# A change to a kernel

A Trainium2 kernel in raw Bass. Each change is traced through the code before it is run; then its result is given, and at the end why.

## The inputs

From the reference program:

~~~python
kernel_name = 'mk_xattn_seq_d1_seqx_r4_6362f5'
~~~

The reference program's inputs, by name, type and shape:

~~~text
x: float32 [16, 112, 320]
ctx_768: float32 [16, 375, 192]
L0_xattn_n1_g: float32 [320]
L0_xattn_n1_b: float32 [320]
L0_xattn_q1: float32 [320, 320]
L0_xattn_k1: float32 [320, 320]
L0_xattn_v1: float32 [320, 320]
L0_xattn_o1_w: float32 [320, 320]
L0_xattn_o1_b: float32 [320]
L0_xattn_n2_g: float32 [320]
L0_xattn_n2_b: float32 [320]
L0_xattn_q2: float32 [320, 320]
L0_xattn_k2: float32 [192, 320]
L0_xattn_v2: float32 [192, 320]
L0_xattn_o2_w: float32 [320, 320]
L0_xattn_o2_b: float32 [320]
L0_xattn_n3_g: float32 [320]
L0_xattn_n3_b: float32 [320]
L0_xattn_ff_w1: float32 [320, 2560]
L0_xattn_ff_b1: float32 [2560]
L0_xattn_ff_w2: float32 [1280, 320]
L0_xattn_ff_b2: float32 [320]
~~~

## The kernel

This version passes the check below. Parts that the changes do not touch are left out, as marked.

~~~python
from contextlib import ExitStack
import concourse.bass as bass
from concourse import mybir
ALU = mybir.AluOpType
ACT = mybir.ActivationFunctionType
AX = mybir.AxisListType
F32 = mybir.dt.float32
F32R = mybir.dt.float32r
BF16 = mybir.dt.bfloat16
B, N, D = 16, 112, 320
H, DH = 20, 16
CTX, J = 192, 375
JP = J + 1
F = 4 * D
PAIRS = B // 2
T = 2 * N
HG = H // 4
JT, JW = 3, J // 3
KT = 3
FT = F // 128
STACK = 6 * DH
# ... lines 22 to 33 left out
    def __init__(self, ctx, nc, name, per, lead=1):
        self.sem = ctx.enter_context(nc.semaphore(name))
        self.per, self.lead = per, lead
    def at(self, p, k):
        if isinstance(p, tuple):
            p, offset = p
            k += offset * self.per
        return p * self.per + (k + self.lead)
# ... lines 42 to 53 left out
        for kind, names, p0, count in parts:
# ... lines 55 to 57 left out
    def number(self, at, name, every=1):
# ... lines 59 to 70 left out
    def wait_used(self, eng, at, name):
        u = self.used[self.slot(at, name)]
        eng.wait_ge(u.sem, self.number(at, name, len(self.banks)) + (1 + u.lead))
# ... lines 74 to 77 left out
def build(nc, x, ctx_t, q1, k1, v1, o1, q2, k2, v2, o2, w1, w2, ln_cols, b1_cols, bias_rows, ident, out):
    top = ExitStack()
    with top:
# ... lines 81 to 86 left out
        x1_scr = dram("x1_scr", [B, N, D], F32)
        def sbt(ctx, name, shape, dt=F32):
            return ctx.enter_context(nc.sbuf_tensor(name, shape, dt))
        ps = top.enter_context(nc.psum_tensor("ps", [128, 8, 512], F32))
# ... lines 91 to 93 left out
        brow = sbt(top, "brow", [N, 3, D])
# ... lines 95 to 153 left out
        def ln_scale(dve, L, n, p, s, src, batches):
            dve.wait_ge(n.rstd_done.sem, n.rstd_done.at(p, s + 1))
            for b in batches:
                ins = dve.tensor_scalar(L.z[:, b, 0:D], src[:, b, :], n.mv[:, b, 0:1], n.rstd[:, b:b + 1],
                                        ALU.subtract, ALU.mult)
            ins.then_inc(n.z_done.sem, 1)
        def ln_rstd(pool, n, p, s, batches):
            c = slice(batches[0], batches[-1] + 1)
            pool.wait_ge(n.aggr_done.sem, n.aggr_done.at(p, s + 1))
            pool.tensor_tensor(n.ve[:, c], n.mv[:, c, 1], epsc[:, c], ALU.add).then_inc(n.var_done.sem, 1)
            pool.wait_ge(n.var_done.sem, n.var_done.at(p, s + 1))
            pool.tensor_tensor(n.rstd[:, c], n.ve[:, c], neghalf[:, c], ALU.pow).then_inc(n.rstd_done.sem, 1)
# ... lines 166 to 202 left out
        def part_first(act, L, p, at, u, use, rows, cols, stored):
            L.dense.wait_ready(act, at, use)
            st = L.stored[u % len(L.stored)]
            act.wait_ge(st.sem, st.at(p, stored))
            act.copy(L.parts[u % len(L.stored)][0:rows, 0, 0:cols], ps[0:rows, L.dense.bank(at, use), 0:cols])\
               .then_inc(L.part0.sem, 1)
        def part_second(act, L, p, at, u, use, rows, cols, stored):
            L.dense.wait_used(act, at, use)
            act.copy(L.parts[u % len(L.stored)][0:rows, 1, 0:cols], L.rest[u % len(L.stored)][0:rows, 0:cols])\
               .then_inc(L.part1.sem, 1)
# ... lines 213 to 372 left out
        def common(ctx, tag, dense_parts, parts_per, slots, slot_stores, maxima, banks, tiles, part_cols):
            L = Loop()
            L.signals = []
            def sig(name, per, lead=1):
                s = Signal(ctx, nc, f"{tag}_{name}", per, lead)
                L.signals.append(s)
                return s
# ... lines 380 to 412 left out
            L.exp_done = sig("exp_done", 2 * HG * tiles, 2)
# ... lines 414 to 419 stand in the diff
            L.xb = sbt(ctx, tag + "_xb", [N, 2, D])
# ... lines 421 to 437 left out
        def begin(eng, L):
            for s in L.signals:
                eng.sem_inc(s.sem, s.lead)
# ... lines 441 to 450 stand in the diff
        wqo = sbt(top, "wqo", [128, 5, 2 * D])
        raw_first = overlay("raw_first", (0, 1))
        wf1 = sbt(top, "wf1", [128, 5, 2 * F])
# ... lines 454 to 465 stand in the diff
            wqk = sbt(ctx, "wqk", [128, 5, 2 * D])
# ... lines 467 to 469 left out
            chunks = [("d", [(q1, 0, D), (k1, D, D)], wqk, 0, 2 * D),
# ... lines 471 to 475 left out
            FIRST, REST = range(3), range(3, len(chunks))
            W = Weights()
# ... lines 478 to 481 left out
            ks = sbt(ctx, "a_ks", [STACK + 2, H, T], BF16)
# ... lines 483 to 487 left out
            ks_ones = Signal(ctx, nc, "ks_ones", 0, 0)
# ... lines 489 to 494 left out
            units_qk = [(u, f"qk{u}", 128, 2 * T if u < 2 else T, 0) for u in range(3)]
            units_k2 = [[(3 + 3 * b + m, f"c{b}k{m}", min(128, D - 128 * m), JP, 48 * (b + 1)) for m in range(KT)]
                        for b in range(2)]
# ... lines 498 to 504 stand in the diff
                            d = d.rearrange("p a b c -> p (a b c)" if len(dst.shape) == 4 else "p a b -> p (a b)")
                        sp.dma_start(d, src).then_inc(const_loaded.sem, 16)
# ... lines 507 to 509 left out
                    def store_qk(s, row):
# ... lines 511 to 565 stand in the diff
                @block.tensor
                def _(pe):
                    def stage_norm(s, at):
                        ln_turn(pe, L, ln1, s, at, ("h0", "h1"))
                    def stage_qk(s, at, i):
                        if i == 0:
                            pe.wait_ge(ln1.h_lo.sem, ln1.h_lo.at(s, 1))
                        blocks = ([(0, 128), (128, 128)], [(256, 128), (384, 128)], [(512, 128)])[i]
                        cols_product(pe, L, at, f"qk{i}", L.hT, wqk, blocks, PASSES_D)
                    def stage_v(at, b):
                        rows_product(pe, L, at, f"v{b}", L.hT, b * N, N, wvo, 0, PASSES_D)
                    def context(p, at, b, i):
# ... lines 578 to 583 left out
                    def group_max(p, g):
                        b, hg = divmod(g, HG)
                        pe.wait_ge(L.max_used.sem, L.max_used.at(p, g - len(L.max_banks) + 1))
                        for hh in range(4):
                            t = slice(b * N, b * N + N)
                            mm = pe.matmul(ps[0:N, L.max_banks[g % len(L.max_banks)], hh * N:hh * N + N], L.qs[0:STACK, 4 * hg + hh, t],
                                           ks[0:STACK, 4 * hg + hh, t], start=True, stop=True)
# ... lines 591 to 597 stand in the diff
                        stage_qk(0, ("pro", 0), i)
                    pe.wait_ge(W.lo.sem, 2)
                    for b in range(2):
                        stage_v(("pro", 0), b)
# ... lines 602 to 625 stand in the diff
# ... lines 626 to 633 left out
# ... lines 634 to 658 stand in the diff
                            L.dense.release(ins, at, f"c{b}v{jt}")
# ... lines 660 to 665 left out
# ... lines 666 to 699 stand in the diff
# ... lines 700 to 702 left out
# ... lines 703 to 722 stand in the diff
                    ln_stats(dve, L, ln1, 0, 0, L.x, range(2))
# ... lines 724 to 770 stand in the diff
# ... lines 771 to 775 left out
                    def context_lo(p, b):
                        pool.wait_ge(ctx_hi.sem, ctx_hi.at(p, b + 1))
                        pool.tensor_tensor(r32(ctxT[:, 1, :]), ctxr[:, 0, :], ctxT[:, 0, :], ALU.subtract)
                        pool.tensor_tensor(r32(ctxT[0:64, 3, :]), ctxr[0:64, 1, :], ctxT[0:64, 2, :], ALU.subtract)\
# ... lines 780 to 809 stand in the diff
                       2, 2, 48, 2 * H, ((4, 5, 0, 1), (4, 5), (6, 7)), JT, 2 * T)
            ln2, ln3 = L.norm(1, 1), L.norm(2, 2)
            BK_ACC = 2
            h3T = sbt(ctx, "h3T", [128, 6, T])
            x3b = sbt(ctx, "x3b", [N, 2, D])
# ... lines 815 to 818 left out
            kc = [sbt(ctx, f"kc{b}", [STACK + 2, H, JP], BF16) for b in range(2)]
            vc = [sbt(ctx, f"vcc{b}", [JW, JT, H * VW]) for b in range(2)]
            ones_done = Signal(ctx, nc, "ones_done", 0, 0)
            x3b_done = L.sig("x3b_done", 1)
# ... lines 823 to 832 left out
            FIRST_HEADS, HEADS, EARLY = 10, 5, 6
            def heads_before(i):
                return range(FIRST_HEADS + HEADS * (i - 1), FIRST_HEADS + HEADS * i) if i else range(FIRST_HEADS)
# ... lines 836 to 842 left out
            with nc.Block() as block:
                @block.sync
                def _(sp):
                    def load_keys(b, row):
                        load_stack(sp, kc[b], K_PARTS, [k2_scr[bass.ds(row, 1), c] for c in range(3)], k_loaded[b].sem)
                    def load_values(b, row):
                        sp.dma_start(vc[b][:].rearrange("p t c -> p (t c)"),
                                     v2_scr[bass.ds(row, 1)].rearrange("a p c -> p (a c)")).then_inc(v_loaded[b].sem, 16)
# ... lines 851 to 853 left out
                    def load_q(s, row):
                        for st in L.stored:
                            sp.wait_ge(st.sem, st.at(s, 48))
                        load_stack(sp, L.qs, Q_PARTS, [q2_scr[bass.ds(row, 1), c] for c in range(3)], q_loaded.sem)
# ... lines 858 to 864 stand in the diff
                    store_q(0, 0)
# ... lines 866 to 873 stand in the diff
# ... lines 874 to 877 left out
                            sp.wait_ge(L.st_ready.sem, L.st_ready.at(p, 2 * HG * JT))
                            load_q((p, 1), p + 1)
# ... lines 880 to 885 stand in the diff
                    store_out(PAIRS - 1, B - 2)
                    sp.wait_ge(out_stored.sem, out_stored.at(PAIRS, 0))
                @block.tensor
                def _(pe):
                    def head_max(p, heads):
                        for m in heads:
                            b, h = divmod(m, H)
                            pe.wait_ge(L.max_used.sem, L.max_used.at(p, m - len(L.max_banks) + 1))
                            pe.matmul(ps[0:N, L.max_banks[m % len(L.max_banks)], 0:J], L.qs[0:STACK, h, b * N:b * N + N],
                                      kc[b][0:STACK, h, 0:J], start=True, stop=True).then_inc(L.max_ready.sem, 1)
                    def feed_up(at, i):
# ... lines 897 to 912 left out
                    def feed(q, at, i):
                        feed_up(at, i)
                        if i >= 2:
                            feed_down(q, i - 2)
                    def stage_norm(s, at):
                        ln_turn(pe, L, ln2, s, at, ("h0", "h1"))
                    def stage_q(s, at, i):
                        if i == 0:
                            pe.wait_ge(ln2.h_lo.sem, ln2.h_lo.at(s, 1))
                        cols_product(pe, L, at, f"q{i}", L.hT, wqo, [[(0, 128), (128, 128)], [(256, 64)]][i], PASSES_D)
# ... lines 923 to 952 stand in the diff
# ... lines 953 to 959 left out
                            if g:
# ... lines 961 to 979 stand in the diff
# ... lines 980 to 982 left out
                def _(act):
                    def gelu(q, at, i):
# ... lines 985 to 989 left out
                    def upper(q, at, i):
                        L.dense.wait_used(act, at, f"f{i}")
                        act.wait_ge(acc_ready.sem, acc_ready.at(q, i + 1 - UR))
                        act.copy(r32(uT[:, i % UR, 0, :]), uf[:, i % 2, :]).then_inc(u_hi.sem, 1)
                    def feed(q, at, i):
                        gelu(q, at, i)
                        if i:
                            upper(q, at, i - 1)
                    ln_hi(act, L, ln2, ("pro", 0), ("h0", "h1"), L.hT)
                    parts_act(act, L, 0, ("pro", 0), units_q)
# ... lines 1000 to 1012 stand in the diff
# ... lines 1013 to 1018 left out
                            if g:
# ... lines 1020 to 1041 stand in the diff
                        ins = dve.scalar_tensor_tensor(out=uf[:, i % 2, :], in0=ps[:, L.dense.bank(at, f"f{i}"), 0:T],
                                                       scalar=b1c[:, i:i + 1], in1=gl[:, i % 2, :], op0=ALU.add, op1=ALU.mult)
                        L.dense.release(ins, at, f"f{i}")
                    def add_out(q):
                        dve.wait_ge(acc_ready.sem, acc_ready.at(q, FT))
                        dve.wait_ge(x3b_done.sem, x3b_done.at(q, 1))
                        for b in range(2):
                            dve.tensor_tensor(x3b[:, b], ps[0:N, BK_ACC + b, 0:D], x3b[:, b], ALU.add).then_inc(acc_used.sem, 1)
                    def head_max(p, heads):
                        for m in heads:
                            max_dve(dve, L, p, m, 1, m // H, m % H, J)
                    dve.wait_ge(L.x_loaded.sem, L.x_loaded.at(0, 16))
# ... lines 1054 to 1057 left out
                    def body(p, at, fed, stage):
                        q = before(p)
# ... lines 1060 to 1079 stand in the diff
                        if stage:
# ... lines 1081 to 1084 left out
                        dve.wait_ge(x3b_done.sem, x3b_done.at(p, 0))
                        tail_add(dve, L, p, 0, at)
                        L.dense.wait_used(dve, at, "o0")
# ... lines 1088 to 1113 stand in the diff
                            pool.tensor_tensor(r32(uT[:, i % UR, 1, :]), uf[:, i % 2, :], uT[:, i % UR, 0, :],
                                               ALU.subtract).then_inc(u_lo.sem, 1)
# ... lines 1116 to 1144 stand in the diff
    import concourse.bacc as bacc
# ... lines 1146 to 1167 left out
~~~

## The check

Each version is built for the chip and then run in the instruction-level simulator with its race detector on. The run must end, and the outputs must be finite and agree with the reference within bounds. A version can fail by a data race, a semaphore race, a deadlock, NaN or inf, wrong values, a read of memory that it has not written, or a refusal by the build. The simulator fills memory that was never written with NaN and refuses most reads of bytes that still belong to an earlier tile.

## Change 1, to the kernel above

~~~diff
--- before.py
+++ after.py
@@ -414,6 +414,7 @@
             L.pv_done = sig("pv_done", 2 * HG, 2)
             L.ot_done = sig("ot_done", 2 * HG, 2)
             L.x_loaded = sig("x_loaded", 16)
+            L.xb_loaded = sig("xb_loaded", 16)
             L.xb_done = sig("xb_done", 1)
             L.tick = sbt(ctx, tag + "_tick", [1, 2])
             L.x = sbt(ctx, tag + "_x", [N, 2, D])
@@ -441,10 +442,15 @@
             eng.memset(ps[:, L.pv_banks[0]:L.pv_banks[1] + 1, 0:N], 0.0)
             eng.memset(L.z[:], 0.0)
             eng.memset(L.nm[:], 0.0)
-        def bias_add(pool, L, p, row, before):
-            if before:
-                L.dense.wait_used(pool, *before)
-            pool.tensor_tensor(L.xb[:], L.x[:], brow[:, row:row + 1, :].broadcast_to([N, 2, D]), ALU.add).then_inc(L.xb_done.sem, 1)
+        def load_x(sp, L, n, before, src):
+            if before is not None:
+                sp.wait_ge(n.z_done.sem, n.z_done.at(before, 1))
+            sp.dma_start(L.x[:], src.rearrange("b n d -> n b d")).then_inc(L.x_loaded.sem, 16)
+        def load_xb(sp, L, src):
+            sp.dma_start(L.xb[:], src.rearrange("b n d -> n b d")).then_inc(L.xb_loaded.sem, 16)
+        def bias_add(pool, L, p, row):
+            pool.wait_ge(L.xb_loaded.sem, L.xb_loaded.at(p, 16))
+            pool.tensor_tensor(L.xb[:], L.xb[:], brow[:, row:row + 1, :].broadcast_to([N, 2, D]), ALU.add).then_inc(L.xb_done.sem, 1)
         def overlay(name, names):
             with ExitStack() as ctx:
                 return [sbt(ctx, f"{name}{i}", [128, 3, 2 * D]) for i in names]
@@ -454,12 +460,11 @@
         wf2 = sbt(top, "wf2", [128, FT, 2, D])
         with ExitStack() as ctx:
             CONTEXT = [[f"c{b}{kind}{m}" for kind in "kv" for m in range(3)] for b in range(2)]
-            BODY = ["c1k0", "c1k1", "c1k2", "h0", "h1", "c1v0", "c1v1", "c1v2", "nm", "qk0", "qk1", "qk2",
-                    "t0a", "t0b", "v0", "t0c", "o0", "t1a", "t1b", "v1", "c0k0", "t1c", "c0k1", "o1", "c0k2",
-                    "c0v0", "c0v1", "c0v2"]
-            STAGE = ["h0", "h1", "qk0", "qk1", "qk2", "v0", "v1"] + CONTEXT[0]
-            L = common(ctx, "a", [("pro", STAGE, 0, 1), ("loop", BODY, 0, PAIRS - 1),
-                                  ("last", [n for n in BODY if n not in STAGE], PAIRS - 1, 1)],
+            BODY = ["h0", "h1", "c1k2", "c1v0", "c1v1", "c1v2", "qk0", "qk1", "qk2", "nm", "c0k0", "c0k1", "c0k2", "c0v0",
+                    "c0v1", "c0v2", "t0a", "t0b", "v0", "t0c", "o0", "t1a", "t1b", "v1", "c1k0", "t1c", "c1k1", "o1"]
+            STAGE = ["h0", "h1", "qk0", "qk1", "qk2", "v0", "v1"] + CONTEXT[0] + CONTEXT[1][0:2]
+            L = common(ctx, "a", [("pro", STAGE, 0, 1), ("loop", BODY, 0, PAIRS - 2),
+                                  ("late", BODY, PAIRS - 2, 1), ("last", [n for n in BODY if n not in STAGE], PAIRS - 1, 1)],
                        9, 3, 16 * 9, 2 * HG, ((2, 3, 0, 1), (2, 3), (4, 5, 6, 7)), 1, 2 * T)
             ln1 = L.norm(0, 1)
             raw_rest = overlay("raw_rest", (0,))
@@ -498,7 +503,7 @@
             with nc.Block() as block:
                 @block.sync
                 def _(sp):
-                    sp.dma_start(L.x[:], x[0:2].rearrange("b n d -> n b d")).then_inc(L.x_loaded.sem, 16)
+                    load_x(sp, L, ln1, None, x[0:2])
                     for dst, src in ((eye, ident), (lnc, ln_cols), (b1c, b1_cols), (brow, bias_rows)):
                         d = dst[:]
                         if len(dst.shape) > 2:
@@ -511,55 +516,66 @@
                         for u, tiles, r0 in ((0, 2, 0), (1, 2, 256), (2, 1, 512)):
                             store_parts(sp, L, s, u, 128, tiles, T,
                                         [qk_scr[bass.ds(row, 1), c, r0:r0 + 128 * tiles] for c in range(3)])
-                    def load_stacks(s, row):
+                    def wait_stored(s, count):
                         for st in L.stored:
-                            sp.wait_ge(st.sem, st.at(s, 48))
+                            sp.wait_ge(st.sem, st.at(s, count))
+                    def load_stacks(row):
                         load_stack(sp, L.qs, Q_PARTS, [qk_scr[bass.ds(row, 1), c, 0:D] for c in range(3)], stack_loaded.sem)
                         load_stack(sp, ks, K_PARTS, [qk_scr[bass.ds(row, 1), c, D:2 * D] for c in range(3)], stack_loaded.sem)
                     load_weights(sp, W, chunks, FIRST)
                     sp.wait_ge(init_done.sem, 1)
                     load_ctx(ctx_t[0:1])
-                    store_qk(0, 0)
-                    load_stacks(0, 0)
+                    load_x(sp, L, ln1, 0, x[2:4])
+                    load_xb(sp, L, x[0:2])
                     sp.wait_ge(ctx_lo.sem, ctx_lo.at(0, 1))
                     load_ctx(ctx_t[1:2])
-                    def store_keys(s, b, row):
-                        for m in range(KT):
+                    def store_keys(s, b, tiles, row):
+                        for m in tiles:
                             store_parts(sp, L, s, 3 + 3 * b + m, min(128, D - 128 * m), 1, JP,
                                         [k2_scr[bass.ds(row, 1), c, 128 * m:min(D, 128 * m + 128)] for c in range(3)])
                     def store_values(at, b, row):
                         L.dense.wait_used(sp, at, f"c{b}v2")
                         sp.dma_start(v2_scr[bass.ds(row, 1)].rearrange("a p c -> p (a c)"),
                                      vc[:, b].rearrange("p t c -> p (t c)")).then_inc(vc_stored[b].sem, 16)
-                    store_keys(0, 0, 0)
+                    store_qk(0, 0)
+                    wait_stored(0, 48)
+                    load_stacks(0)
+                    store_keys(0, 0, range(3), 0)
                     store_values(("pro", 0), 0, 0)
+                    store_keys(0, 1, range(2), 1)
                     def body(p, at):
-                        last = at[0] == "last"
-                        if not last:
-                            sp.wait_ge(L.xb_done.sem, L.xb_done.at(p, 1))
-                            sp.dma_start(L.x[:], x[bass.ds(2 * p + 2, 2)].rearrange("b n d -> n b d")).then_inc(L.x_loaded.sem, 16)
+                        stage = at[0] != "last"
+                        if stage:
                             sp.wait_ge(ctx_lo.sem, ctx_lo.at(p, 2))
                             load_ctx(ctx_t[bass.ds(2 * p + 2, 1)])
                         else:
                             load_weights(sp, W, chunks, REST[:1])
-                        store_keys(p, 1, 2 * p + 1)
+                        store_keys(p, 1, range(2, 3), 2 * p + 1)
                         store_values(at, 1, 2 * p + 1)
+                        if at[0] == "loop":
+                            load_x(sp, L, ln1, (p, 1), x[bass.ds(2 * p + 4, 2)])
+                        if not stage:
+                            load_weights(sp, W, chunks, REST[1:3])
                         negmax_send(sp, L, at, "nm", range(2))
-                        if last:
-                            load_weights(sp, W, chunks, REST[1:])
-                        else:
-                            store_qk((p, 1), p + 1)
+                        if stage:
                             sp.wait_ge(ctx_lo.sem, ctx_lo.at((p, 1), 1))
                             load_ctx(ctx_t[bass.ds(2 * p + 3, 1)])
+                            store_qk((p, 1), p + 1)
+                            store_keys((p, 1), 0, range(3), 2 * p + 2)
+                            store_values(at, 0, 2 * p + 2)
                             sp.wait_ge(L.st_ready.sem, L.st_ready.at(p, 2 * HG))
-                            load_stacks((p, 1), p + 1)
-                            store_keys((p, 1), 0, 2 * p + 2)
+                            wait_stored((p, 1), 96)
+                            load_stacks(p + 1)
+                            store_keys((p, 1), 1, range(2), 2 * p + 3)
                         L.dense.wait_used(sp, at, "o1")
                         sp.dma_start(x1_scr[bass.ds(2 * p, 2)].rearrange("b n d -> n b d"), L.xo[:]).then_inc(xo_stored.sem, 16)
-                        if not last:
-                            store_values(at, 0, 2 * p + 2)
-                    with sp.Fori(0, PAIRS - 1) as p:
+                        if stage:
+                            load_xb(sp, L, x[bass.ds(2 * p + 2, 2)])
+                        else:
+                            load_weights(sp, W, chunks, REST[3:])
+                    with sp.Fori(0, PAIRS - 2) as p:
                         body(p, ("loop", p))
+                    body(PAIRS - 2, ("late", PAIRS - 2))
                     body(PAIRS - 1, ("last", PAIRS - 1))
                     for s in [*L.stored, *vc_stored, xo_stored]:
                         sp.wait_ge(s.sem, s.at(PAIRS, 0))
@@ -591,7 +607,6 @@
                         mm.then_inc(L.max_ready.sem, 1)
                     pe.wait_ge(const_loaded.sem, 64)
                     pe.wait_ge(init_done.sem, 1)
-                    pe.wait_ge(ks_ones.sem, 1)
                     pe.wait_ge(W.lo.sem, 1)
                     stage_norm(0, ("pro", 0))
                     for i in range(3):
@@ -602,24 +617,28 @@
                     pe.wait_ge(W.lo.sem, 3)
                     for i in range(6):
                         context(0, ("pro", 0), 0, i)
+                    for i in range(2):
+                        context(0, ("pro", 0), 1, i)
+                    pe.wait_ge(ks_ones.sem, 1)
                     def body(p, at):
-                        stage = at[0] == "loop"
+                        stage = at[0] != "last"
+                        if stage:
+                            stage_norm((p, 1), at)
+                        for i in range(2, 6):
+                            context(p, at, 1, i)
                         pe.wait_ge(stack_loaded.sem, stack_loaded.at(p, stack_loaded.per))
-                        for g in range(4):
+                        for g in range(2 * HG):
                             group_max(p, g)
-                        for i in range(6):
-                            context(p, at, 1, i)
-                            if i == 2 and stage:
-                                stage_norm((p, 1), at)
-                            group_max(p, 4 + i)
+                            if stage and g in (3, 5, 7):
+                                stage_qk((p, 1), at, (g - 3) // 2)
                         negmax_turn(pe, L, p, at, "nm", range(2))
-                        if stage:
-                            for i in range(2):
-                                stage_qk((p, 1), at, i)
                         for g in range(2 * HG):
+                            if g == 0 and stage:
+                                for i in range(2):
+                                    context((p, 1), at, 0, i)
                             scores_pe(pe, L, p, g, ks, 1, N, (g // HG) * N)
-                            if g == 1 and stage:
-                                stage_qk((p, 1), at, 2)
+                            if 1 <= g <= 4 and stage:
+                                context((p, 1), at, 0, g + 1)
                             if g == HG + 1:
                                 tail_turn(pe, L, p, 0, at)
                                 if stage:
@@ -634,25 +653,23 @@
                         tail_turn(pe, L, p, 1, at)
                         if stage:
                             stage_v(at, 1)
-                            context((p, 1), at, 0, 0)
+                            context((p, 1), at, 1, 0)
                         tail_return(pe, L, 1, at)
                         if stage:
-                            context((p, 1), at, 0, 1)
+                            context((p, 1), at, 1, 1)
                         tail_product(pe, L, 1, at, wvo, D)
-                        if stage:
-                            for i in range(2, 6):
-                                context((p, 1), at, 0, i)
-                    with pe.Fori(0, PAIRS - 1) as p:
+                    with pe.Fori(0, PAIRS - 2) as p:
                         body(p, ("loop", p))
+                    body(PAIRS - 2, ("late", PAIRS - 2))
                     body(PAIRS - 1, ("last", PAIRS - 1))
                 @block.scalar
                 def _(act):
                     def context_hi(p, b):
                         act.wait_ge(ctx_loaded.sem, ctx_loaded.at(p, 48 * (b + 1)))
                         act.copy(r32(ctxT[:, 0:3:2, :]), ctxr[:, :, :]).then_inc(ctx_hi.sem, 1)
-                    def context_values(p, at, b):
+                    def context_values(p, at, b, tiles):
                         act.wait_ge(vc_stored[b].sem, vc_stored[b].at(p, 0))
-                        for jt in range(JT):
+                        for jt in tiles:
                             L.dense.wait_ready(act, at, f"c{b}v{jt}")
                             ins = act.copy(vc[:, b, jt].rearrange("p (h c) -> p h c", c=VW)[:, :, 0:DH],
                                            ps[0:JW, L.dense.bank(at, f"c{b}v{jt}"), 0:D].rearrange("p (h d) -> p h d", d=DH))
@@ -666,34 +683,38 @@
                     act.wait_ge(init_done.sem, 1)
                     split_hi(act, W, chunks, range(1))
                     ln_hi(act, L, ln1, ("pro", 0), ("h0", "h1"), L.hT)
-                    split_hi(act, W, chunks, range(1, 2))
+                    split_hi(act, W, chunks, range(1, 3))
+                    context_hi(0, 0)
                     parts_act(act, L, 0, ("pro", 0), units_qk)
-                    split_hi(act, W, chunks, range(2, 3))
                     for b in range(2):
                         stage_values(("pro", 0), b)
-                    context_hi(0, 0)
                     parts_act(act, L, 0, ("pro", 0), units_k2[0])
-                    context_values(0, ("pro", 0), 0)
+                    context_values(0, ("pro", 0), 0, range(JT))
+                    context_hi(0, 1)
+                    parts_act(act, L, 0, ("pro", 0), units_k2[1][:2])
                     def body(p, at):
-                        stage = at[0] == "loop"
-                        context_hi(p, 1)
-                        parts_act(act, L, p, at, units_k2[1])
+                        stage = at[0] != "last"
                         if stage:
                             ln_hi(act, L, ln1, at, ("h0", "h1"), L.hT)
-                        context_values(p, at, 1)
-                        if stage:
-                            parts_act(act, L, (p, 1), at, units_qk[:2])
+                        parts_act(act, L, p, at, units_k2[1][2:])
+                        context_values(p, at, 1, range(JT))
+                        if stage:
+                            context_hi((p, 1), 0)
+                            parts_act(act, L, (p, 1), at, units_qk)
+                            parts_act(act, L, (p, 1), at, units_k2[0][:2])
                         else:
-                            split_hi(act, W, chunks, REST[:2])
+                            split_hi(act, W, chunks, REST[:3])
                         for g in range(2 * HG):
                             exp_act(act, L, p, g, 1, N)
                             if stage:
                                 if g == 1:
-                                    part_first(act, L, (p, 1), at, *units_qk[2])
+                                    part_first(act, L, (p, 1), at, *units_k2[0][2])
                                 if g == 2:
-                                    part_second(act, L, (p, 1), at, *units_qk[2])
-                                if g == 3:
-                                    context_hi((p, 1), 0)
+                                    part_second(act, L, (p, 1), at, *units_k2[0][2])
+                                if 2 <= g <= 4:
+                                    context_values((p, 1), at, 0, range(g - 2, g - 1))
+                                if g == HG:
+                                    context_hi((p, 1), 1)
                                 if g == HG + 1:
                                     stage_values(at, 0)
                             if g == HG + 2:
@@ -703,20 +724,19 @@
                         values_act(act, L, p, 2 * HG - 1)
                         if stage:
                             stage_values(at, 1)
-                            part_first(act, L, (p, 1), at, *units_k2[0][0])
+                            part_first(act, L, (p, 1), at, *units_k2[1][0])
                         tail_hi(act, L, p, 1, at)
                         if stage:
-                            part_second(act, L, (p, 1), at, *units_k2[0][0])
-                            parts_act(act, L, (p, 1), at, units_k2[0][1:])
-                            context_values((p, 1), at, 0)
-                    with act.Fori(0, PAIRS - 1) as p:
+                            part_second(act, L, (p, 1), at, *units_k2[1][0])
+                            parts_act(act, L, (p, 1), at, units_k2[1][1:2])
+                    with act.Fori(0, PAIRS - 2) as p:
                         body(p, ("loop", p))
+                    body(PAIRS - 2, ("late", PAIRS - 2))
                     body(PAIRS - 1, ("last", PAIRS - 1))
-                    split_hi(act, W, chunks, REST[2:])
+                    split_hi(act, W, chunks, REST[3:])
                 @block.vector
                 def _(dve):
                     begin(dve, L)
-                    dve.memset(ks[STACK:STACK + 2], 1.0).then_inc(ks_ones.sem, 1)
                     dve.wait_ge(const_loaded.sem, 64)
                     dve.wait_ge(init_done.sem, 1)
                     dve.wait_ge(L.x_loaded.sem, L.x_loaded.at(0, 16))
@@ -724,47 +744,52 @@
                     ln_scale(dve, L, ln1, 0, 0, L.x, range(2))
                     split_lo(dve, W, chunks, range(1))
                     ln_whole(dve, L, ln1, 0, ("pro", 0), ("h0", "h1"))
-                    split_lo(dve, W, chunks, range(1, 2))
+                    split_lo(dve, W, chunks, range(1, 3))
                     parts_dve(dve, L, 0, ("pro", 0), units_qk)
-                    split_lo(dve, W, chunks, range(2, 3))
+                    dve.memset(ks[STACK:STACK + 2], 1.0).then_inc(ks_ones.sem, 1)
+                    dve.wait_ge(L.x_loaded.sem, L.x_loaded.at(1, 16))
+                    ln_stats(dve, L, ln1, 1, 0, L.x, range(2))
                     parts_dve(dve, L, 0, ("pro", 0), units_k2[0])
+                    ln_scale(dve, L, ln1, 1, 0, L.x, range(2))
+                    parts_dve(dve, L, 0, ("pro", 0), units_k2[1][:2])
                     def body(p, at):
-                        stage = at[0] == "loop"
+                        stage, far = at[0] != "last", at[0] == "loop"
+                        if stage:
+                            ln_whole(dve, L, ln1, (p, 1), at, ("h0", "h1"))
+                        parts_dve(dve, L, p, at, units_k2[1][2:])
                         for g in range(2 * HG):
-                            if g == 4 and stage:
-                                dve.wait_ge(L.x_loaded.sem, L.x_loaded.at((p, 1), 16))
-                                ln_stats(dve, L, ln1, (p, 1), 0, L.x, range(2))
-                            if 4 <= g < 4 + KT:
-                                if g == 6 and stage:
-                                    ln_scale(dve, L, ln1, (p, 1), 0, L.x, range(2))
-                                parts_dve(dve, L, p, at, [units_k2[1][g - 4]])
-                            if g == 2 * HG - 1 and stage:
-                                ln_whole(dve, L, ln1, (p, 1), at, ("h0", "h1"))
                             max_dve(dve, L, p, g, 4, g // HG, 4 * (g % HG), N)
                             if g % HG == HG - 1:
                                 negmax_dve(dve, L, p, g // HG, g + 1)
+                            if stage and g in (5, 7):
+                                parts_dve(dve, L, (p, 1), at, [units_qk[(g - 5) // 2]])
                         negmax_rows(dve, L, p, at, "nm", range(2))
                         if stage:
-                            parts_dve(dve, L, (p, 1), at, units_qk)
+                            parts_dve(dve, L, (p, 1), at, units_qk[2:])
+                            parts_dve(dve, L, (p, 1), at, units_k2[0])
                         else:
-                            split_lo(dve, W, chunks, REST[:2])
+                            split_lo(dve, W, chunks, REST[:3])
+                        if far:
+                            dve.wait_ge(L.x_loaded.sem, L.x_loaded.at((p, 2), 16))
+                            ln_stats(dve, L, ln1, (p, 2), 0, L.x, range(2))
                         dve.wait_ge(xo_stored.sem, xo_stored.at(p, 0))
                         tail_divide(dve, L, p, 0, at)
+                        if far:
+                            ln_scale(dve, L, ln1, (p, 2), 0, L.x, range(2))
                         tail_lo(dve, L, p, 0, at)
                         tail_add(dve, L, p, 0, at)
                         tail_divide(dve, L, p, 1, at)
                         if stage:
-                            parts_dve(dve, L, (p, 1), at, units_k2[0][:1])
+                            parts_dve(dve, L, (p, 1), at, units_k2[1][:1])
                         tail_lo(dve, L, p, 1, at)
                         if stage:
-                            parts_dve(dve, L, (p, 1), at, units_k2[0][1:2])
+                            parts_dve(dve, L, (p, 1), at, units_k2[1][1:2])
                         tail_add(dve, L, p, 1, at)
-                        if stage:
-                            parts_dve(dve, L, (p, 1), at, units_k2[0][2:])
-                    with dve.Fori(0, PAIRS - 1) as p:
+                    with dve.Fori(0, PAIRS - 2) as p:
                         body(p, ("loop", p))
+                    body(PAIRS - 2, ("late", PAIRS - 2))
                     body(PAIRS - 1, ("last", PAIRS - 1))
-                    split_lo(dve, W, chunks, REST[2:])
+                    split_lo(dve, W, chunks, REST[3:])
                 @block.gpsimd
                 def _(pool):
                     pool.memset(neghalf[:], -0.5)
@@ -780,30 +805,36 @@
                             .then_inc(ctx_lo.sem, 1)
                     ln_rstd(pool, ln1, 0, 0, range(2))
                     ln_lo(pool, L, ln1, ("pro", 0), ("h0", "h1"), L.hT)
+                    context_lo(0, 0)
                     parts_pool(pool, L, 0, units_qk)
-                    context_lo(0, 0)
-                    bias_add(pool, L, 0, 0, (("pro", 0), "h1"))
+                    bias_add(pool, L, 0, 0)
+                    ln_rstd(pool, ln1, 1, 0, range(2))
                     parts_pool(pool, L, 0, units_k2[0])
+                    context_lo(0, 1)
+                    parts_pool(pool, L, 0, units_k2[1][:2])
                     def body(p, at):
-                        stage = at[0] == "loop"
-                        context_lo(p, 1)
-                        if stage:
-                            ln_rstd(pool, ln1, (p, 1), 0, range(2))
-                        parts_pool(pool, L, p, units_k2[1])
+                        stage = at[0] != "last"
                         if stage:
                             ln_lo(pool, L, ln1, at, ("h0", "h1"), L.hT)
+                        parts_pool(pool, L, p, units_k2[1][2:])
+                        if stage:
+                            context_lo((p, 1), 0)
                             parts_pool(pool, L, (p, 1), units_qk)
-                            context_lo((p, 1), 0)
                             parts_pool(pool, L, (p, 1), units_k2[0])
-                            bias_add(pool, L, (p, 1), 0, (at, "o1"))
-                    with pool.Fori(0, PAIRS - 1) as p:
+                            if at[0] == "loop":
+                                ln_rstd(pool, ln1, (p, 2), 0, range(2))
+                            context_lo((p, 1), 1)
+                            parts_pool(pool, L, (p, 1), units_k2[1][:2])
+                            bias_add(pool, L, (p, 1), 0)
+                    with pool.Fori(0, PAIRS - 2) as p:
                         body(p, ("loop", p))
+                    body(PAIRS - 2, ("late", PAIRS - 2))
                     body(PAIRS - 1, ("last", PAIRS - 1))
         with ExitStack() as ctx:
-            BODY = ["f0", "f1", "f2", "f3", "nm0", "f4", "f5", "nm1", "f6", "h0", "h1", "t0a", "t0b", "q0", "t0c", "q1", "o0",
-                    "f7", "t1a", "t1b", "f8", "t1c", "f9", "o1", "g0", "g1"]
+            BODY = ["g0", "g1", "f0", "f1", "f2", "f3", "nm0", "f4", "f5", "f6", "nm1", "f7", "h0", "h1", "t0a", "t0b", "q0",
+                    "t0c", "q1", "o0", "f8", "t1a", "t1b", "t1c", "o1", "f9"]
             STAGE = ["h0", "h1", "q0", "q1"]
-            FEED = [f"f{i}" for i in range(FT)]
+            FEED = ["g0", "g1"] + [f"f{i}" for i in range(FT)]
             L = common(ctx, "c", [("pro", STAGE, 0, 1), ("first", [n for n in BODY if n not in FEED], 0, 1),
                                   ("loop", BODY, 1, PAIRS - 2), ("last", [n for n in BODY if n not in STAGE], PAIRS - 1, 1),
                                   ("epi", FEED, PAIRS, 1)],
@@ -858,7 +889,8 @@
                     def store_out(q, row):
                         sp.wait_ge(acc_used.sem, acc_used.at(q, 2))
                         sp.dma_start(out[bass.ds(row, 2)].rearrange("b n d -> n b d"), x3b[:]).then_inc(out_stored.sem, 16)
-                    sp.dma_start(L.x[:], x1_scr[0:2].rearrange("b n d -> n b d")).then_inc(L.x_loaded.sem, 16)
+                    load_x(sp, L, ln2, None, x1_scr[0:2])
+                    load_xb(sp, L, x1_scr[0:2])
                     for b in range(2):
                         load_keys(b, b)
                         load_values(b, b)
@@ -866,8 +898,7 @@
                     load_q(0, 0)
                     def body(p, at, feed, stage):
                         if stage:
-                            sp.wait_ge(L.xb_done.sem, L.xb_done.at(p, 1))
-                            sp.dma_start(L.x[:], x1_scr[bass.ds(2 * p + 2, 2)].rearrange("b n d -> n b d")).then_inc(L.x_loaded.sem, 16)
+                            load_x(sp, L, ln2, p, x1_scr[bass.ds(2 * p + 2, 2)])
                         negmax_send(sp, L, at, "nm1", range(2))
                         if stage:
                             sp.wait_ge(L.st_ready.sem, L.st_ready.at(p, HG * JT))
@@ -880,6 +911,8 @@
                             load_keys(1, 2 * p + 3)
                             sp.wait_ge(L.pv_done.sem, L.pv_done.at(p, 2 * HG))
                             load_values(1, 2 * p + 3)
+                            L.dense.wait_used(sp, at, "o1")
+                            load_xb(sp, L, x1_scr[bass.ds(2 * p + 2, 2)])
                         if feed:
                             store_out(before(p), 2 * p - 2)
                     for_pairs(sp, body)
@@ -923,30 +956,33 @@
                     stage_norm(0, ("pro", 0))
                     for i in range(2):
                         stage_q(0, ("pro", 0), i)
-                    pe.wait_ge(ones_done.sem, 2)
                     def body(p, at, fed, stage):
                         q = before(p)
                         pe.wait_ge(q_loaded.sem, q_loaded.at(p, 96))
                         pe.wait_ge(k_loaded[0].sem, k_loaded[0].at(p, 96))
+                        if fed:
+                            ln_turn(pe, L, ln3, q, at, ("g0", "g1"))
                         for i in range(EARLY + 1):
                             if heads_before(i)[0] == H:
                                 pe.wait_ge(k_loaded[1].sem, k_loaded[1].at(p, 96))
                             head_max(p, heads_before(i))
                             if i == 4:
                                 negmax_turn(pe, L, p, at, "nm0", range(1))
-                            if fed and i < EARLY:
+                            if fed:
                                 if i == 0:
                                     pe.wait_ge(ln3.h_lo.sem, ln3.h_lo.at(q, 1))
                                 feed(q, at, i)
                         negmax_turn(pe, L, p, at, "nm1", range(1, 2))
                         if fed:
-                            feed(q, at, EARLY)
-                        if stage:
-                            stage_norm((p, 1), at)
+                            feed(q, at, EARLY + 1)
+                        else:
+                            pe.wait_ge(ones_done.sem, 2)
                         for g in range(2 * HG):
                             if g % HG == 0:
                                 pe.wait_ge(v_loaded[g // HG].sem, v_loaded[g // HG].at(p, 16))
                             scores_pe(pe, L, p, g, kc[g // HG], JT, JW, 0)
+                            if g == 1 and stage:
+                                stage_norm((p, 1), at)
                             if g == HG + 1:
                                 tail_turn(pe, L, p, 0, at)
                                 if stage:
@@ -961,19 +997,18 @@
                                 values_pe(pe, L, p, g - 1, vc[(g - 1) // HG], JT, JW)
                         values_pe(pe, L, p, 2 * HG - 1, vc[1], JT, JW)
                         if fed:
-                            feed(q, at, 7)
+                            feed(q, at, 8)
                         tail_turn(pe, L, p, 1, at)
                         if fed:
-                            feed(q, at, 8)
+                            feed_down(q, 7)
                         tail_return(pe, L, 1, at)
-                        if fed:
-                            feed(q, at, 9)
                         tail_product(pe, L, 1, at, wqo, D)
                         if fed:
+                            feed_up(at, 9)
                             feed_down(q, 8)
                             feed_down(q, 9)
-                        ln_turn(pe, L, ln3, p, at, ("g0", "g1"))
                     for_pairs(pe, body)
+                    ln_turn(pe, L, ln3, PAIRS - 1, ("epi", PAIRS), ("g0", "g1"))
                     pe.wait_ge(ln3.h_lo.sem, ln3.h_lo.at(PAIRS - 1, 1))
                     for i in range(FT):
                         feed(PAIRS - 1, ("epi", PAIRS), i)
@@ -1000,13 +1035,14 @@
                     def body(p, at, fed, stage):
                         q = before(p)
                         if fed:
-                            for i in range(EARLY + 1):
+                            ln_hi(act, L, ln3, at, ("g0", "g1"), h3T)
+                            for i in range(EARLY + 2):
                                 feed(q, at, i)
-                            upper(q, at, EARLY)
-                        if stage:
-                            ln_hi(act, L, ln2, at, ("h0", "h1"), L.hT)
+                            upper(q, at, EARLY + 1)
                         for g in range(2 * HG):
                             exp_act(act, L, p, g, JT, JW)
+                            if g == 1 and stage:
+                                ln_hi(act, L, ln2, at, ("h0", "h1"), L.hT)
                             if g == HG + 1 and stage:
                                 part_first(act, L, (p, 1), at, *units_q[0])
                             if g == HG + 2:
@@ -1020,22 +1056,20 @@
                                 values_act(act, L, p, g - 1)
                         values_act(act, L, p, 2 * HG - 1)
                         if fed:
-                            gelu(q, at, 7)
-                            feed(q, at, 8)
+                            gelu(q, at, 8)
+                            upper(q, at, 8)
                         tail_hi(act, L, p, 1, at)
                         if fed:
-                            feed(q, at, 9)
+                            gelu(q, at, 9)
                             upper(q, at, 9)
-                        ln_hi(act, L, ln3, at, ("g0", "g1"), h3T)
                     for_pairs(act, body)
+                    ln_hi(act, L, ln3, ("epi", PAIRS), ("g0", "g1"), h3T)
                     for i in range(FT):
                         feed(PAIRS - 1, ("epi", PAIRS), i)
                     upper(PAIRS - 1, ("epi", PAIRS), FT - 1)
                 @block.vector
                 def _(dve):
                     begin(dve, L)
-                    for b in range(2):
-                        dve.memset(kc[b][STACK:STACK + 2], 1.0).then_inc(ones_done.sem, 1)
                     def gate(q, at, i):
                         dve.wait_ge(gelu_done.sem, gelu_done.at(q, i + 1))
                         dve.wait_ge(u_lo.sem, u_lo.at(q, i - 1))
@@ -1060,20 +1094,27 @@
                         for i in range(EARLY + 1):
                             if i == 4:
                                 negmax_dve(dve, L, p, 0, H)
-                            head_max(p, heads_before(i))
+                            if i == 0:
+                                head_max(p, heads_before(0)[:3])
+                                if fed:
+                                    ln_whole(dve, L, ln3, q, at, ("g0", "g1"))
+                                head_max(p, heads_before(0)[3:])
+                            else:
+                                head_max(p, heads_before(i))
                             if i == 4:
                                 negmax_rows(dve, L, p, at, "nm0", range(1))
-                            if fed and i < EARLY:
+                            if i == EARLY:
+                                negmax_dve(dve, L, p, 1, 2 * H)
+                            if fed:
                                 gate(q, at, i)
                             if stage and i == 2:
                                 dve.wait_ge(L.x_loaded.sem, L.x_loaded.at((p, 1), 16))
                                 ln_stats(dve, L, ln2, (p, 1), 0, L.x, range(2))
                             if stage and i == 4:
                                 ln_scale(dve, L, ln2, (p, 1), 0, L.x, range(2))
-                        negmax_dve(dve, L, p, 1, 2 * H)
                         negmax_rows(dve, L, p, at, "nm1", range(1, 2))
                         if fed:
-                            gate(q, at, EARLY)
+                            gate(q, at, EARLY + 1)
                         if stage:
                             ln_whole(dve, L, ln2, (p, 1), at, ("h0", "h1"))
                         tail_divide(dve, L, p, 0, at)
@@ -1088,26 +1129,26 @@
                         ln_stats(dve, L, ln3, p, 0, L.xo, range(1))
                         ln_scale(dve, L, ln3, p, 0, L.xo, range(1))
                         if fed:
-                            gate(q, at, 7)
+                            gate(q, at, 8)
                         tail_divide(dve, L, p, 1, at)
-                        if fed:
-                            gate(q, at, 8)
                         tail_lo(dve, L, p, 1, at)
-                        if fed:
-                            gate(q, at, 9)
                         tail_add(dve, L, p, 1, at)
                         L.dense.wait_used(dve, at, "o1")
                         ln_stats(dve, L, ln3, p, 1, L.xo, range(1, 2))
                         ln_scale(dve, L, ln3, p, 1, L.xo, range(1, 2))
-                        ln_whole(dve, L, ln3, p, at, ("g0", "g1"))
-                        if fed:
+                        if fed:
+                            gate(q, at, 9)
                             add_out(q)
                     for_pairs(dve, body)
+                    ln_whole(dve, L, ln3, PAIRS - 1, ("epi", PAIRS), ("g0", "g1"))
                     for i in range(FT):
                         gate(PAIRS - 1, ("epi", PAIRS), i)
                     add_out(PAIRS - 1)
                 @block.gpsimd
                 def _(pool):
+                    def residual(q, last):
+                        pool.wait_ge(out_stored.sem, out_stored.at(last, 16))
+                        pool.tensor_tensor(x3b[:], L.xo[:], brow[:, 2:3, :].broadcast_to([N, 2, D]), ALU.add).then_inc(x3b_done.sem, 1)
                     def lower(q, tiles):
                         for i in tiles:
                             pool.wait_ge(u_hi.sem, u_hi.at(q, i + 1))
@@ -1116,29 +1157,33 @@
                     ln_rstd(pool, ln2, 0, 0, range(2))
                     ln_lo(pool, L, ln2, ("pro", 0), ("h0", "h1"), L.hT)
                     parts_pool(pool, L, 0, units_q)
-                    bias_add(pool, L, 0, 1, (("pro", 0), "h1"))
+                    for b in range(2):
+                        pool.memset(kc[b][STACK:STACK + 2], 1.0).then_inc(ones_done.sem, 1)
+                        pool.wait_ge(ones_done.sem, b + 1)
                     def body(p, at, fed, stage):
                         q = before(p)
                         if fed:
+                            ln_lo(pool, L, ln3, at, ("g0", "g1"), h3T)
+                            residual(q, (p, -2))
+                        bias_add(pool, L, p, 1)
+                        if fed:
                             lower(q, range(2))
                         if stage:
                             ln_rstd(pool, ln2, (p, 1), 0, range(2))
                         if fed:
-                            lower(q, range(2, EARLY + 1))
+                            lower(q, range(2, EARLY + 2))
                         if stage:
                             ln_lo(pool, L, ln2, at, ("h0", "h1"), L.hT)
                             parts_pool(pool, L, (p, 1), units_q)
                         ln_rstd(pool, ln3, p, 0, range(1))
                         if fed:
-                            lower(q, range(EARLY + 1, FT))
+                            lower(q, range(EARLY + 2, FT - 1))
                         ln_rstd(pool, ln3, p, 1, range(1, 2))
-                        if stage:
-                            bias_add(pool, L, (p, 1), 1, (at, "o1"))
-                        ln_lo(pool, L, ln3, at, ("g0", "g1"), h3T)
-                        if fed:
-                            pool.wait_ge(out_stored.sem, out_stored.at(q, 16))
-                        pool.tensor_tensor(x3b[:], L.xo[:], brow[:, 2:3, :].broadcast_to([N, 2, D]), ALU.add).then_inc(x3b_done.sem, 1)
+                        if fed:
+                            lower(q, range(FT - 1, FT))
                     for_pairs(pool, body)
+                    ln_lo(pool, L, ln3, ("epi", PAIRS), ("g0", "g1"), h3T)
+                    residual(PAIRS - 1, PAIRS - 2)
                     lower(PAIRS - 1, range(FT))
 def kernel(**inputs):
     import numpy as np
~~~

### Trace

1. Hunks in order.
- `common`: new `xb_loaded` (per 16, lead 1).
- `load_x` waits `z_done`; `load_xb` fills `L.xb`; `bias_add` works in place.
- Block a, `BODY`: 28 names reordered, part "late" added, `c1k0`, `c1k1` staged.
- SP a: x two pairs ahead, `wait_stored`, stores and `REST` loads moved.
- PE, ACT, DVE, Pool a: reordered; `ks` memset and `ks_ones` wait later.
- Block c, `BODY`: `g0`, `g1` join `FEED`.
- SP c: `load_x`, `load_xb`.
- PE, ACT, DVE c: ln3 opens the next body, feeds shifted, ln2 turn at g == 1.
- Pool c: `kc` memsets, `residual`, `bias_add` at body start.

2. Does PE follow the ring lists? Block a: h0, h1, c1k2, c1v0-2, qk0-2 (g = 3, 5, 7), nm, c0k0-1 (g = 0), c0k2 to c0v2 (g = 1..4), t0a, t0b, v0, t0c, o0 (g = 6..8), then after the loop t1a, t1b, v1, c1k0, t1c, c1k1, o1. Block c: g0, g1, f0-f3, nm0, f4-f6, nm1, f7, h0, h1, and later f8, t1a-c, o1, f9. Both match `BODY`. The lengths 28 and 26 divide by the last bank tuples, 4 and 2. The ring's numbering is left out.

3. Can `L.x` be overwritten early? `at(p, k)` is p·per + k + lead. The second prologue load waits `z_done` ≥ 2, raised by `ln_scale` of pair 0, after DVE passed `x_loaded` ≥ 17. Loop p waits `z_done` ≥ p+3: two prologue scales plus one per earlier body plus lead give p+3. DVE waits `x_loaded.at((p, 2), 16)` = 16(p+3)+1, and p+3 loads exist: 49 at p = 0, 129 at p = 5, rows 14..15. Block c waits p+2, met by pair p's ln2 scale. `bias_add` no longer reads `L.x`, so the reload no longer needs the removed `xb_done` wait for it.

4. Who writes `L.xb` first? `load_xb`, then `pool.wait_ge(L.xb_loaded.sem, L.xb_loaded.at(p, 16))` = 16p+17. Each block issues 1 + 7 loads for 8 adds. Each reload follows `L.dense.wait_used(sp, at, "o1")`. `tail_add` is left out; DVE's `wait_used(dve, at, "o1")` directly after it marks it as the releaser. One load is in flight at a time.

5. Do the `stored` counts hold? Three slots, 144 per pair, 48 per unit. Slot 0 carries qk0, c0k0, c1k0 of pair s, waiting 0, 48, 96. Slot 2 carries qk2(s), c0k2(s), then c1k2(s) in body s, then qk2(s+1). Unit order 0..8 per pair is kept on ACT, DVE, Pool and SP. In the body, c0 stores are issued behind the qk stores. `wait_stored((p, 1), 96)` asks for everything issued: 241 at p = 0, before c1k0-1 go out. The prologue waits 49 with only qk issued.

6. Is `ctxT` rewritten under PE? `context_hi((p, 1), 0)` follows `context_values(p, at, 1, ...)`, which waited ready on c1v2. `context_hi((p, 1), 1)` at g = 5 follows c0v2 at g = 4. The prologue's `context_hi(0, 1)` follows `context_values(0, ..., 0, ...)`. Reloads of `ctxr` wait `ctx_lo`; the late body loads rows 14 and 15. `vc[:, 0]` waits `vc_stored[0].at((p, 1), 0)`, pair p's store from the body before.

7. Is there a cycle in block a? DVE's qk0 part at g = 5 needs ACT's `part_first`, which needs PE's qk0 after group 3 and the c1k0(p) store of the previous body. ACT's c0k0 needs slot 0 at 48; SP reaches `store_qk` after `negmax_send` and `ctx_lo.at((p, 1), 1)`, both produced without any exp. DVE's c0k2 needs `part_first` after exp 1, and PE issues c0k2 after scores 1. In the last body SP loads `REST[1:3]` before `negmax_send`. With two raw slots the chain is hi 0, lo 0, load, send. `split_lo(REST[:3])` follows `negmax_rows`, which needs PE and the previous pair's `negmax_send`, and `split_hi(REST[:3])` precedes every exp. The chain ends; the weight helpers are left out.

8. Are the ones rows written in time? The `ks[96:98]` memset raises `ks_ones`; PE waits 1 before the loop. The `kc[b][96:98]` memsets are GpSimd writes to SBUF from partition 96, each followed by `pool.wait_ge(ones_done.sem, b + 1)`. `head_max` reads `kc[b][0:STACK]` only, and `pe.wait_ge(ones_done.sem, 2)` stands before the first scores of the unfed body.

9. `L.z` serves ln2 and ln3: does one overwrite the other? ln3's scales end body p−1; PE turns them at the start of body p; DVE's `ln_whole` for g0, g1 at i = 0 precedes ln2's scale at i = 4. ln2's turn at g = 1 feeds `ln_whole` for h0, h1, which precedes ln3's next scale on DVE. `h3T` is rewritten behind the g0 turn, issued after `feed_up(at, 9)`; the Trainium skill (PSUM — Partial Sum Buffer) states that matmuls complete in program order. The waits inside `ln_whole` are left out.

10. `residual` counts. In body p it waits `out_stored.at((p, -2), 16)` = 16(p−1) + lead: no store at p = 1, six at p = 7, which is all issued through body p−1. The epilogue waits `at(6, 16)`, seven stores. `x3b_done` reaches p+1 in body p. That equals `x3b_done.at(p, 0)`, guarding `tail_add`'s rewrite of `L.xo`, and `at(q, 1)` for `add_out`. The final wait is 9: eight residuals plus lead. The read of `L.xo` follows `ln_lo` for g0, g1, downstream of ln3's scale of those bytes.

11. Is there a cycle in block c with two banks? f7 needs f6 released: gate 6 precedes `negmax_rows` nm1. h1 needs f7: gate 7 needs gelu 7 and lower 5, both before any exp. `upper` 7 needs 8−UR downs and PE has issued 6; `upper` 8 needs 9−UR with 7 issued. `UR` is left out; `upper` 7 with 6 downs issued requires UR ≥ 2. Pool's lower 8 precedes `ln_rstd(ln3, p, 1)` and needs upper 8, which precedes `tail_hi`. f9 needs t1c only; gate 9 follows, and the next g1 takes f9's bank after it.

12. Weighing. No space grows beyond two semaphores, every count meets its increments, and no printed wait closes a cycle. The riskiest new access is the reload of `L.xb` under `tail_add`, closed by `L.dense.wait_used(sp, at, "o1")`; next comes `residual`'s write of `x3b`, closed by the `out_stored` wait. The remaining exposure lies in helpers left out. The forecast is a pass.

Verdict before the run: it passes the check (chance of passing: 77 in 100).

### Result

The version failed with a data race.

~~~text
RaceCondition: Serialization hazard (Pool instruction with Q7 core 6 writing SBUF partitions 96-111 then Pool instruction with Q7 core 0 writing SBUF partitions 96-111): the earlier instruction is Pool instruction #168 and engine Pool is only synchronized with Pool instructions through #167 when the current instruction issues; two Q7 cores both reading, or both writing, the same 16 SBUF partitions at the same time can corrupt data and hang the Pool engine (seen on trn2 hardware). Make the Pool engine wait for the earlier instruction's completion before it issues the current one.
Earlier instruction:
I-7071 :  PL TensorTensor wait:S[c_part1]>=2 out=[dt.bfloat16@c_parts0_set+896:[[1344, 128], [1, 448]]] in=[dt.float32@c_rest0_set:[[448, 128], [1, 448]], dt.bfloat16@c_parts0_set+448:[[1344, 128], [1, 448]]] op=AluOpType.subtract  update:S[c_part2]++1
Current instruction:
I-7074 :  PL Memset out=[dt.bfloat16@kc0_set+721920:[[7520, 2], [1, 7520]]] mode=Const constant=16256  update:S[ones_done]++1
~~~

## Trying a fix

The code places the `kc` memsets after `parts_pool(pool, L, 0, units_q)`, but step 8 counts only the waits behind them. Core 6 of the earlier subtract, from partition 0, and core 0 of the memset, from 96, both write partitions 96-111. Pool must wait before the first memset; `rstd_done`, printed, can supply that wait.

~~~diff
--- before.py
+++ after.py
@@ -1156,9 +1156,10 @@
                                                ALU.subtract).then_inc(u_lo.sem, 1)
                     ln_rstd(pool, ln2, 0, 0, range(2))
-                    ln_lo(pool, L, ln2, ("pro", 0), ("h0", "h1"), L.hT)
-                    parts_pool(pool, L, 0, units_q)
+                    pool.wait_ge(ln2.rstd_done.sem, ln2.rstd_done.at(0, 1))
                     for b in range(2):
                         pool.memset(kc[b][STACK:STACK + 2], 1.0).then_inc(ones_done.sem, 1)
                         pool.wait_ge(ones_done.sem, b + 1)
+                    ln_lo(pool, L, ln2, ("pro", 0), ("h0", "h1"), L.hT)
+                    parts_pool(pool, L, 0, units_q)
                     def body(p, at, fed, stage):
                         q = before(p)
~~~

The first memset now waits for the Pool instruction directly in front of it, the power in `ln_rstd`, with the count that `ln_scale` already uses. The existing `ones_done` waits cover the second memset and `ln_lo` behind it. No count or space changes, and neither memset needs another engine, so no cycle can form. What remains is a fault later in block c that the stop at the memset hid. Chance of passing: 85 in 100.

The patched version passed the check.

The run confirms the order: the memsets end before `ln_lo` and the `units_q` parts start. It was not run on a chip. The patch cures the fault and keeps the memsets on GpSimd, with `ln_lo` and the parts now behind them. A wait on the semaphore `c_part2` behind `parts_pool` is another place. "Neither memset needs another engine" overlooks `pool.wait_ge(n.aggr_done.sem, ...)` in `ln_rstd`, now as before in front of them.

## Why change 1 failed

The deciding rule is the message's: two Q7 cores must not both write, or both read, the same 16 partitions at once, even in different tensors. The Trainium skill (GPSIMD Engine Reference) states that consecutive Pool instructions are no barrier between cores. In the earlier passing kernel DVE ran the memsets, with no Q7 core involved. On trn2 such overlap has been seen to corrupt data and hang the engine; whether the cores meet depends on timing.

The trace in hindsight. Step 8 went wrong. It looked at the wait behind each memset and at the PE readers, and did not ask what separated the first memset from the preceding `parts_pool(pool, L, 0, units_q)`.

The printed code showed the gap. The memset had changed engine from DVE to GpSimd, it covered two partitions from `STACK` = 96, and it had a same-engine wait after it but none before. The q0 blocks `(0, 128), (128, 128)` pointed to a 128-partition predecessor covering 96-111.

Step 12's ranking of the `L.xb` reload as the riskiest access missed this memset. The run of the patched version showed no second fault.

To carry over. When a change puts an instruction on GpSimd or moves one there, compare its start partitions with those of the GpSimd instructions before it as well as after it. Where two of them both write, or both read, the same 16 partitions through different Q7 cores, even in different tensors, the earlier one must have completed before the later one issues. A semaphore wait between them for the earlier instruction's completion ensures this, and a different order may let a wait that is already there do it.
